# A change to a kernel

A Trainium2 kernel in Tile. Each change is traced through the code before it is run; then its result is given, and at the end why.

## The inputs

The reference program's inputs, by name, type and shape:

~~~text
L0_attn_x: float32 [8, 1024, 256]
L0_attn_w_qkva: float32 [768, 256]
L0_attn_gamma: float32 [256]
L0_ffn_router_w: float32 [256, 8]
L0_ffn_w0_kernel: float32 [8, 256, 1368]
L0_ffn_w1_kernel: float32 [8, 256, 1368]
L0_ffn_wo_kernel: float32 [8, 1368, 256]
~~~

## The kernel

This version passes the check below. Parts that the changes do not touch are left out, as marked.

~~~python
from contextlib import ExitStack
import concourse.bass as bass
import concourse.tile as tile
from concourse import mybir
from concourse.masks import make_identity, make_upper_triangular
from concourse._compat import with_exitstack
FP = mybir.dt.float32
I32 = mybir.dt.int32
BF = mybir.dt.bfloat16
AF = mybir.ActivationFunctionType
ALU = mybir.AluOpType
AX = mybir.AxisListType
@with_exitstack
def kernel_body(
    ctx: ExitStack,
    tc: tile.TileContext,
    x: bass.AP,
    w_qkva: bass.AP,
    gamma: bass.AP,
    router_w: bass.AP,
    w0: bass.AP,
    w1: bass.AP,
    wo: bass.AP,
    out: bass.AP,
):
    nc = tc.nc
    P = 128
    B, N, D = x.shape
    NE, _, H = w0.shape
    KC = D // P
    G, S = B, N
    CAP = (int(2.0 * S / NE) + 3) // 4 * 4
    NH = CAP // P
    U = 512
    UT = U // P
    UPG = S // U
    TPG = S // P
    NC_H = -(-H // P)
    HS = [min(P, H - c * P) for c in range(NC_H)]
    HF = H // P
    EPS = 1e-5
    GB = 2
    NB = G // GB
    T = GB * TPG
    UB = GB * UPG
    NS = -(-NC_H // 2)
    SW = [min(2 * P, H - s * 2 * P) for s in range(NS)]
    const = ctx.enter_context(tc.tile_pool(name="const", bufs=1))
    wpool = ctx.enter_context(tc.tile_pool(name="weights", bufs=8))
    pa = ctx.enter_context(tc.tile_pool(name="tokens", bufs=1))
    pg = ctx.enter_context(tc.tile_pool(name="gate", bufs=1))
    route = ctx.enter_context(tc.tile_pool(name="route", bufs=2))
    pb = ctx.enter_context(tc.tile_pool(name="experts", bufs=2))
    dram = ctx.enter_context(tc.tile_pool(name="dram", bufs=1, space=bass.MemoryType.DRAM))
    psum = ctx.enter_context(tc.tile_pool(name="psum", bufs=1, space=bass.MemoryType.PSUM))
    def bank(tag, name):
        return psum.tile([P, 512], FP, tag=tag, name=name, bufs=1)
    def ps_a(name):
        return bank("aside", name)
    turn = [0]
    def ps_first(name):
        turn[0] += 1
        return bank(("z", "y0", "pa", "y1", "pb", "y2", "y3")[turn[0] % 7], name)
    gam = const.tile([P, KC], FP, tag="gam", name="gam")
    nc.scalar.dma_start(gam, gamma.rearrange("(c p) -> p c", p=P))
    wr = const.tile([P, KC, NE], FP, tag="wr", name="wr")
    nc.scalar.dma_start(wr, router_w.rearrange("(c p) e -> p c e", p=P))
    wq_sb = [pb.tile([P, 3, D], FP, tag="xc", name=f"wq_{i}", bufs=2) for i in range(2)]
    def load_x(u):
        b, hf = divmod(u, UPG)
        t = pa.tile([P, UT, D], FP, tag="xt", name=f"xt{u}", bufs=4)
        nc.sync.dma_start(t, x[b, hf * U : (hf + 1) * U, :].rearrange("(i p) d -> p i d", p=P))
        return t
    def load_w(b, e, s):
        lo, w = s * 2 * P, SW[s]
        a = wpool.tile([P, 2, KC, 2 * P], FP, tag="w01", name=f"w01_{b}_{e}_{s}", bufs=7)
        nc.sync.dma_start(a[:, 0, :, :w], w0[e, :, lo : lo + w].rearrange("(k p) h -> p k h", p=P))
        nc.sync.dma_start(a[:, 1, :, :w], w1[e, :, lo : lo + w].rearrange("(k p) h -> p k h", p=P))
        return a
    def load_wo(b, e, s):
        lo, w = s * 2 * P, SW[s]
        o = wpool.tile([P, 2, D], FP, tag="wo", name=f"wo_{b}_{e}_{s}")
        if w == 2 * P:
            nc.sync.dma_start(o, wo[e, lo : lo + w, :].rearrange("(c p) d -> p c d", p=P))
        else:
            nc.sync.dma_start(o[:w, 0, :], wo[e, lo : lo + w, :])
        return o
# ... lines 88 to 95 left out
    ident = const.tile([P, P], FP, tag="ident", name="ident")
    make_identity(nc, ident)
    before = const.tile([P, P], FP, tag="before", name="before")
    make_upper_triangular(nc, before, val=1.0, diag=False)
    ones = const.tile([P, P], FP, tag="ones", name="ones")
    nc.gpsimd.memset(ones, 1.0)
    slots = const.tile([P, CAP], BF, tag="slots", name="slots")
    nc.gpsimd.iota(slots, pattern=[[1, CAP]], base=0, channel_multiplier=0,
                   allow_small_or_imprecise_dtypes=True)
    desc = const.tile([P, NE], FP, tag="desc", name="desc")
    nc.gpsimd.iota(desc, pattern=[[-1, NE]], base=NE, channel_multiplier=0,
                   allow_small_or_imprecise_dtypes=True)
    rows = const.tile([P, 2, TPG], FP, tag="rows", name="rows")
# ... lines 109 to 112 left out
    power = const.tile([P, 2, UT], FP, tag="power", name="power")
    nc.gpsimd.memset(power, -0.5)
    wT = const.tile([P, KC, 3 * D], FP, tag="wT", name="wT")
    for k in range(KC):
        for half in range(2):
            pw = ps_first(f"pw_{k}_{half}")
            for c in range(3):
                nc.tensor.transpose(
                    pw[:, c * P : (c + 1) * P],
                    wq_sb[half][:, c, k * P : (k + 1) * P],
                    ident,
                )
            nc.scalar.activation(
                wT[:, k, half * 3 * P : (half + 1) * 3 * P], pw[:, : 3 * P],
                AF.Copy, scale=gam[:, k : k + 1],
            )
    xn_d = [dram.tile([S, D], FP, tag=f"xn{g}", name=f"xn{g}") for g in range(G)]
    y_d = [dram.tile([NE * CAP, D], FP, tag=f"y{g}", name=f"y{g}") for g in range(G)]
    x1_d = [dram.tile([U, D], FP, tag=f"x1{u}", name=f"x1{u}") for u in range(G * UPG)]
    logits, gates, yrow, tok = {}, {}, {}, {}
    def moments(t, src, nm, half):
        if half == 0:
            t["st"] = pa.tile([P, UT, 6], FP, tag="bst", name=f"bst_{nm}", bufs=2)
            t["mv"] = pa.tile([P, UT, 2], FP, tag="bmv", name=f"bmv_{nm}", bufs=3)
        for i in range(half * UT // 2, (half + 1) * UT // 2):
            nc.vector.bn_stats(t["st"][:, i, :], src[:, i, :])
            nc.vector.bn_aggr(t["mv"][:, i, :], t["st"][:, i, :])
        if half == 1:
            k = 2 if nm[0] == "a" else 1
            r = t["r"] = pa.tile([P, k, UT], FP, tag=f"r{k}", name=f"r_{nm}", bufs=3)
            nc.gpsimd.tensor_scalar(r[:, 0, :], t["mv"][:, :, 1], EPS, None, ALU.add)
            if k == 2:
                nc.gpsimd.tensor_scalar(r[:, 1, :], t["mv"][:, :, 1], 1e-37, None, ALU.max)
            nc.gpsimd.tensor_tensor(r, r, power[:, :k, :], ALU.pow)
    def scale_rows(dst, src, mv, rs):
        for i in range(UT):
            nc.vector.tensor_scalar(
                dst[:, i, :], src[:, i, :], mv[:, i, 0:1], rs[:, i : i + 1],
                ALU.subtract, ALU.mult,
            )
    def to_channels(dst, src, k, nm, ps):
        pt = ps(f"pt_{nm}_{k}")
        for i in range(UT):
            nc.tensor.transpose(
                pt[:, i * P : (i + 1) * P], src[:, i, k * P : (k + 1) * P], ident
            )
        nc.scalar.copy(dst[:, k, :], pt)
    mid_front = []
    alone = [True]
    carry, last_choice = {}, {}
    def unit_steps(u, ps):
        b, hf = divmod(u, UPG)
        t = {}
        def first_moments(half):
            if half == 0:
                for later in (u, u + 1):
                    if later < G * UPG and later not in xts:
                        xts[later] = load_x(later)
            moments(t, xts[u], f"a{u}", half)
        def first_norm():
            r, mv = t["r"], t["mv"]
            sc = pa.tile([P, UT], FP, tag="sc", name=f"sc_{u}", bufs=2)
            nc.vector.scalar_tensor_tensor(
                sc, r[:, 0, :], 1e12 * float(D) ** 0.5, r[:, 1, :], ALU.mult, ALU.min
            )
            t["h"] = pa.tile([P, UT, D], FP, tag="h", name=f"h_{u}")
# ... lines 179 to 181 left out
            off = pa.tile([P, UT], FP, tag="off", name=f"off_{u}", bufs=2)
# ... lines 183 to 188 left out
        def h_channels(k):
            if k == 0:
                t["hT"] = pa.tile([P, KC, U], FP, tag="hT", name=f"hT_{u}", bufs=2)
            to_channels(t["hT"], t["h"], k, f"h{u}", ps)
        def project(c, nm):
            pp = ps(f"p{nm}_{u}_{c}")
            for k in range(KC):
                nc.tensor.matmul(
                    pp, lhsT=wT[:, k, c * P : (c + 1) * P], rhs=t["hT"][:, k, :],
                    start=(k == 0), stop=(k == KC - 1),
                )
            return pp
        def gate_a(c):
            ap = project(2 * KC + c, "a")
            at = pa.tile([P, U], FP, tag="at", name=f"at_{u}_{c}", bufs=2)
            nc.scalar.activation(at, ap, AF.Tanh, scale=0.5)
            i = nc.gpsimd.tensor_scalar(at, at, 0.5, 0.5, ALU.mult, ALU.add)
            if u == UB - 1:
                mid_front.append(i)
            t["at", c] = at
        def scan(c):
            kvp = project(KC + c, "kv")
            y = pa.tile([P, U], FP, tag=f"y{c}", name=f"y_{u}_{c}", bufs=2)
            first = 0.0 if hf == 0 else carry[c][:, U - 1 : U]
            nc.vector.tensor_tensor_scan(y, t["at", c], kvp, first, ALU.mult, ALU.add)
            carry[c] = y
        def mix(c):
            if c == 0:
                t["oT"] = pa.tile([P, KC, U], FP, tag="oT", name=f"oT_{u}")
            qp = project(c, "q")
            nc.vector.tensor_tensor(t["oT"][:, c, :], qp, carry[c], ALU.mult)
        def to_tokens(j):
            po = ps(f"po_{u}_{j}")
            for i in range(2):
                for c in range(KC):
                    nc.tensor.transpose(
                        po[:, i * D + c * P : i * D + (c + 1) * P],
                        t["oT"][:, c, (2 * j + i) * P : (2 * j + i + 1) * P],
                        ident,
                    )
            xs = xts[u][:, 2 * j : 2 * j + 2, :].rearrange("p i d -> p (i d)")
            nc.vector.tensor_tensor(xs, po, xs, ALU.add)
        def second_moments(half):
            if half == 0:
                nc.sync.dma_start(x1_d[u].rearrange("(i p) d -> p i d", p=P), xts[u])
            moments(t, xts[u], f"f{u}", half)
        def second_norm():
            xn = pa.tile([P, UT, D], FP, tag="xn", name=f"xn_{u}", bufs=1)
            scale_rows(xn, xts.pop(u), t["mv"], t["r"][:, 0, :])
            nc.sync.dma_start(
                xn_d[b][hf * U : (hf + 1) * U, :].rearrange("(i p) d -> p i d", p=P), xn
            )
            t["xn"] = xn
        def x_channels(k):
            if k == 0:
                t["xnT"] = pa.tile([P, KC, U], FP, tag="xnT", name=f"xnT_{u}")
            to_channels(t["xnT"], t["xn"], k, f"x{u}", ps)
        def router():
            blk, ub = divmod(u, UB)
            if ub == 0:
                logits[blk] = route.tile([P, T, NE], FP, tag="logits", name=f"logits{blk}", bufs=1)
# ... lines 250 to 261 left out
        def each(f):
            return [lambda c=c: f(c) for c in range(KC)]
# ... lines 264 to 268 left out
    def gate_steps(n):
        V = nc.vector
        tt = V.tensor_tensor
        v = {}
        def over_e(a):
            return a.unsqueeze(2).to_broadcast([P, T, NE])
        def ten(tag, shape):
            v[tag] = pg.tile(shape, FP, tag=tag, name=f"{tag}_{n}")
            return v[tag]
        def softmax():
            gates[n] = route.tile([P, 2, T], FP, tag="gates", name=f"gates{n}", bufs=3)
            yrow[n] = route.tile([P, 2, T], I32, tag="yrow", name=f"yrow{n}", bufs=3)
            tok[n] = route.tile([P, GB, NH, NE], I32, tag="tok", name=f"tok{n}", bufs=2)
            L = logits[n]
            raw = ten("raw", [P, T, NE])
            red = ten("red", [P, T])
            V.tensor_reduce(red, L, AX.X, ALU.max)
            tt(raw, L, over_e(red), ALU.subtract)
            nc.scalar.activation(raw, raw, AF.Exp)
        def softmax_sum():
            raw, red = v["raw"], v["red"]
            V.tensor_reduce(red, raw, AX.X, ALU.add)
            V.reciprocal(red, red)
            tt(raw, raw, over_e(red), ALU.mult)
# ... lines 293 to 308 left out
        def counts():
            m = v["m"]
            mg = m.rearrange("p r (g j) e -> p r g j e", g=GB)
            mc = ten("mc", [P, 2, GB, TPG + 1, NE])
            V.memset(mc[:, :, :, 0, :], 0.0)
            for j in range(TPG):
                tt(mc[:, :, :, j + 1, :], mc[:, :, :, j, :], mg[:, :, :, j, :], ALU.add)
            v["mc"] = mc
# ... lines 317 to 331 left out
        def places():
# ... lines 333 to 350 left out
            if n == NB - 1:
# ... lines 352 to 357 left out
                last_pos = route.tile([P, T], FP, tag="last_pos", name="last_pos", bufs=1)
                last_gate = route.tile([P, T], FP, tag="last_gate", name="last_gate", bufs=1)
# ... lines 360 to 367 left out
            tn = pg.tile([P, 2, T, 2, NE], BF, tag="tn", name=f"tn_{n}")
# ... lines 369 to 380 left out
        def one_hot(gl, part):
            pos = v["pos"]
            for q in range(part * 8, part * 8 + 8):
                r, j = divmod(q, TPG)
                t = gl * TPG + j
                at = pg.tile([P, CAP], BF, tag="oneh", name=f"oneh_{n}_{gl}_{q}", bufs=16)
                V.tensor_scalar(at, slots, pos[:, r, t : t + 1], None, ALU.is_equal)
                hot[gl, q] = at
        def tokens(gl):
# ... lines 390 to 402 left out
            td = pg.tile([P, NH, NE], FP, tag="td", name=f"td_{n}_{gl}")
# ... lines 404 to 410 left out
    def combine_steps(n):
        xs, rows_of, spare = {}, {}, []
        def spare_rows():
            r = []
            for pool, tag, k in ((pb, "xc", 2), (pa, "h", 1), (pa, "oT", 1), (pb, "yT", 1)):
                for i in range(k):
                    t = pool.tile([P, UT, D], FP, tag=tag, name=f"far_{tag}_{i}", bufs=k)
                    r += [t[:, q, :] for q in range(UT)]
            for tag in ("y0", "y1"):
                for i in range(2):
                    t = pa.tile([P, 2, D], FP, tag=tag, name=f"far_{tag}_{i}", bufs=2)
                    r += [t[:, q, :] for q in range(2)]
            return r + [
                pb.tile([P, D], FP, tag="yg", name=f"far_yg_{i}", bufs=4) for i in range(4)
            ]
        def fetch(u, i):
            b, hf = divmod(u, UPG)
            if i == 0:
                if n == NB - 1:
                    xs[u] = pa.tile([P, UT, D], FP, tag="xt", name=f"xc{u}", bufs=4)
                    late_rows[u] = xs[u]
                    if u == n * UB:
                        spare.extend(spare_rows())
                else:
                    xs[u] = pb.tile([P, UT, D], FP, tag="xc", name=f"xc{u}", bufs=2)
                nc.sync.dma_start(xs[u], x1_d[u].rearrange("(i p) d -> p i d", p=P))
            t = (u - n * UB) * UT + i
            n_rows = (NE - (n == NB - 1)) * CAP
            rows_of[u, i] = []
            for r in range(2):
                if n == NB - 1:
                    yg = spare.pop(0)
                else:
                    yg = pb.tile([P, D], FP, tag="yg", name=f"yg_{u}_{i}_{r}", bufs=4)
                nc.gpsimd.indirect_dma_start(
                    out=yg, out_offset=None, in_=y_d[b][:n_rows, :],
                    in_offset=bass.IndirectOffsetOnAxis(ap=yrow[n][:, r, t : t + 1], axis=0),
                )
                rows_of[u, i].append(yg)
        def add(u, i, vector=True):
            b, hf = divmod(u, UPG)
            t = (u - n * UB) * UT + i
            for r, yg in enumerate(rows_of.pop((u, i))):
                gate, row = gates[n][:, r, t : t + 1], xs[u][:, i, :]
                if vector:
                    nc.vector.scalar_tensor_tensor(row, yg, gate, row, ALU.mult, ALU.add)
                else:
                    nc.gpsimd.tensor_scalar(yg, yg, gate, None, ALU.mult)
                    nc.gpsimd.tensor_tensor(row, row, yg, ALU.add)
            if i == UT - 1 and n < NB - 1:
                nc.sync.dma_start(
                    out[b, hf * U : (hf + 1) * U, :].rearrange("(i p) d -> p i d", p=P),
                    xs.pop(u),
                )
        return [(lambda u=u, i=i: fetch(u, i), lambda u=u, i=i, **k: add(u, i, **k))
                for u in range(n * UB, (n + 1) * UB) for i in range(UT)]
    late_rows, places_of = {}, {}
    def last_expert_steps():
        lo = (NB - 1) * UB
        def by_token(u, j):
            at = pa.tile([P, 2, CAP], FP, tag="at", name=f"sent_{u}_{j}", bufs=2)
            for i in range(2):
                t = (u - lo) * UT + 2 * j + i
                nc.vector.tensor_scalar(
                    at[:, i, :], slots, last_choice["pos"][:, t : t + 1], last_choice["gate"][:, t : t + 1],
                    ALU.is_equal, ALU.mult,
                )
            places_of[u, j] = at
        def by_slot(u, j):
            if j == 0:
                places_of[u] = pa.tile(
                    [P, NH, U], FP, tag=("hT", "hT", "xn", "xnT")[u - lo], name=f"places_{u}",
                    bufs=(2, 2, 1, 1)[u - lo]
                )
            pt = ps_a(f"pt_s{u}_{j}")
            for i in range(2):
                for hh in range(NH):
                    nc.tensor.transpose(
                        pt[:, (hh * 2 + i) * P : (hh * 2 + i + 1) * P],
                        places_of[u, j][:, i, hh * P : (hh + 1) * P], ident,
                    )
            nc.scalar.copy(
                places_of[u][:, :, 2 * j * P : (2 * j + 2) * P],
                pt.rearrange("p (h s) -> p h s", h=NH),
            )
        return [f for u in range(lo, lo + UB) for j in range(2)
                for f in (lambda u=u, j=j: by_token(u, j), lambda u=u, j=j: by_slot(u, j))]
    def add_last_expert(u, ot):
        b, hf = divmod(u, UPG)
        for j in range(2):
            pc = bank(("z", "pa", "pb", "aside")[(2 * u + j) % 4], f"pc_{u}_{j}")
            for i in range(2):
                for hh in range(NH):
# ... lines 504 to 508 left out
            xs = late_rows[u][:, 2 * j : 2 * j + 2, :].rearrange("p i d -> p (i d)")
            nc.vector.tensor_tensor(xs, pc, xs, ALU.add)
            r0 = hf * U + j * 2 * P
            nc.sync.dma_start(
                out[b, r0 : r0 + 2 * P, :].rearrange("(i p) d -> p i d", p=P),
                late_rows[u][:, 2 * j : 2 * j + 2, :],
            )
    units = [(n, e) for n in range(NB) for e in range(NE)]
    sets = [(n, e, s) for n, e in units for s in range(NS)]
    w01, wos, sums, inputs, cols, tbs = {}, {}, {}, {}, {}, {}
    def gather_unit(n, e):
        xs = []
        for q in range(GB * NH):
            gl, hh = divmod(q, NH)
            xg = pb.tile([P, D], FP, tag="xg", name=f"xg_{n}_{e}_{q}", bufs=4)
            nc.gpsimd.indirect_dma_start(
                out=xg, out_offset=None, in_=xn_d[n * GB + gl][:, :],
                in_offset=bass.IndirectOffsetOnAxis(ap=tok[n][:, gl, hh, e : e + 1], axis=0),
            )
            xs.append(xg)
        inputs[n, e] = xs
    def input_channels(n, e, k):
        if k == 0:
            cols[n, e] = pb.tile([P, KC, GB, CAP], FP, tag="xT", name=f"xT_{n}_{e}")
        pt = ps_a(f"px_{n}_{e}_{k}")
        for q in range(UT):
            nc.tensor.transpose(
                pt[:, q * P : (q + 1) * P], inputs[n, e][q][:, k * P : (k + 1) * P], ident
            )
        nc.vector.tensor_copy(cols[n, e][:, k, :, :].rearrange("p g s -> p (g s)"), pt)
    def column_sums(n, e, half):
        xT = cols[n, e]
        b11, b12, b21, b22 = xT[:, 0, 0], xT[:, 0, 1], xT[:, 1, 0], xT[:, 1, 1]
        if half == 0:
            tbs[n, e] = pb.tile([P, 4, CAP], FP, tag="tb", name=f"tb_{n}_{e}")
        tb = tbs[n, e]
        t1, t2, t3, t4 = (tb[:, i, :] for i in range(4))
        V = nc.vector
        if half == 0:
            V.tensor_tensor(t1, b12, b11, ALU.subtract)
            V.tensor_tensor(t2, b22, t1, ALU.subtract)
            return
        V.tensor_tensor(t3, b22, b12, ALU.subtract)
        V.tensor_tensor(t4, b21, t2, ALU.subtract)
        cols[n, e] = b11, b21, b22, t1, t2, t3, t4
    def row_sums(j):
        n, e, s = sets[j]
        w = SW[s]
        (a11, a12), (a21, a22) = [[w01[j][:, r, k, :w] for k in range(KC)] for r in range(2)]
        sb = pb.tile([P, 4, 2 * P], FP, tag="sb", name=f"sb_{n}_{e}_{s}")
        s1, s2, s3, s4 = (sb[:, i, :w] for i in range(4))
        eng = nc.vector if j >= len(sets) - NS + 2 else nc.gpsimd
        eng.tensor_tensor(s1, a21, a22, ALU.add)
        eng.tensor_tensor(s2, s1, a11, ALU.subtract)
        eng.tensor_tensor(s3, a11, a21, ALU.subtract)
        eng.tensor_tensor(s4, a12, s2, ALU.subtract)
        sums[j] = a11, a12, a22, s1, s2, s3, s4
    osums, osums_of = {}, set()
    def plain(n, e):
        return n == NB - 1 and e >= NE - 2
    def out_sums(j):
        n, e, s = sets[j]
        if s == NS - 1 or plain(n, e):
            return
        a11, a12, a21, a22 = [
            wos[j][:, k, i * P : (i + 1) * P] for i in range(2) for k in range(2)
        ]
        so = pb.tile([P, 4, P], FP, tag="so", name=f"so_{n}_{e}_{s}", bufs=2)
        s1, s2, s3, s4 = (so[:, i, :] for i in range(4))
        eng = nc.gpsimd
        eng.tensor_tensor(s1, a21, a22, ALU.add)
        eng.tensor_tensor(s2, s1, a11, ALU.subtract)
        eng.tensor_tensor(s3, a11, a21, ALU.subtract)
        eng.tensor_tensor(s4, a12, s2, ALU.subtract)
        osums[j] = a11, a12, a22, s1, s2, s3, s4
        osums_of.add(j)
    class Set:
        def __init__(self, j):
            self.j = j
            self.n, self.e, self.s = sets[j]
            self.nq = min(2, NC_H - 2 * self.s)
            self.hs = HS[2 * self.s]
            self.wide = slice(0, self.nq * CAP)
            self.a = sums.pop(j)
            self.b = cols[self.n, self.e]
        def mm(self, ps, a, b, first):
            hs = self.hs
            for i in range(self.nq):
                nc.tensor.matmul(
                    ps[:hs, i * CAP : (i + 1) * CAP], lhsT=a[:, i * hs : (i + 1) * hs], rhs=b,
                    start=first and i == 0, stop=True, skip_group_check=True,
                )
        def ten(self, tag, nm, bufs):
            t = pb.tile([P, 2 * CAP], FP, tag=tag, name=f"{nm}_{self.n}_{self.e}_{self.s}", bufs=bufs)
            return t[: self.hs, self.wide]
        def cut(self, ps):
            return ps[: self.hs, self.wide]
    ys = {}
    def keep_output(n, e, gl, ps):
        ot = pb.tile([P, NH, D], FP, tag="ot", name=f"ot_{n}_{e}_{gl}")
        nc.scalar.copy(ot.rearrange("p h d -> p (h d)"), ps)
        if (n, e) == units[-1]:
            ys[gl] = ot
            return
        nc.sync.dma_start(
            y_d[n * GB + gl][e * CAP : (e + 1) * CAP, :].rearrange("(h p) d -> p h d", p=P), ot
        )
    def outputs(st, part):
        gl, hh = divmod(part, 2)
        n, e, s, hs = st.n, st.e, st.s, st.hs
        if part % 2 == 0 and s == 0:
            ys[n, e, gl] = bank(f"y{gl}", f"py_{n}_{e}_{gl}")
        po = ys[n, e, gl]
        for i in range(st.nq):
            nc.tensor.matmul(
                po[:, hh * D : (hh + 1) * D],
                lhsT=st.hid[:hs, gl, i, hh * P : (hh + 1) * P], rhs=wos[st.j][:hs, i, :],
                start=(s == 0 and hh == 0 and i == 0), stop=True, skip_group_check=True,
            )
        if part % 2 == 1 and s == NS - 1:
            keep_output(n, e, gl, ys.pop((n, e, gl)))
    ACC = {"p1": (0, 0), "p6": (0, 1), "p2": (1, 0), "p3": (1, 1), "p7": (2, 0), "p5": (2, 1),
           "p4": (3, 0), "x": (3, 1)}
    def add_product(st, name, lhsT, rhs):
        n, e = st.n, st.e
        i, half = ACC[name]
        fresh = (n, e, i) not in ys
        if fresh:
            ys[n, e, i] = bank(f"y{i}", f"acc_{n}_{e}_{i}")
        nc.tensor.matmul(
            ys[n, e, i][:, half * CAP : (half + 1) * CAP], lhsT=lhsT, rhs=rhs,
            start=fresh, stop=True, skip_group_check=True,
        )
    def hid_sums(st):
        b11, b12, b21, b22 = [st.hid[:, g, k, :] for k in range(2) for g in range(2)]
        tw = pb.tile([P, 4, CAP], FP, tag="tw", name=f"tw_{st.n}_{st.e}_{st.s}", bufs=1)
        t1, t2, t3, t4 = (tw[:, i, :] for i in range(4))
        V = nc.vector
        V.tensor_tensor(t1, b12, b11, ALU.subtract)
        V.tensor_tensor(t2, b22, t1, ALU.subtract)
        V.tensor_tensor(t3, b22, b12, ALU.subtract)
        V.tensor_tensor(t4, b21, t2, ALU.subtract)
        st.t = t1, t2, t3, t4
    def out_work(st):
        if st is None:
            return [], [], []
        parts = [lambda q=q: outputs(st, q) for q in range(4)]
        if plain(st.n, st.e):
            return parts[:2], [], parts[2:]
        if st.s == NS - 1:
            def one(name, g, i):
                hs = st.hs
                add_product(st, name, wos[st.j][:hs, 0, i * P : (i + 1) * P], st.hid[:hs, g, 0, :])
            return (
                [lambda: one("p2", 0, 0), lambda: one("p3", 0, 1)],
                [lambda: one("p4", 1, 0), lambda: one("x", 1, 1)], [],
            )
        a11, a12, a22, s1, s2, s3, s4 = osums.pop(st.j)
        b11, b21, b22 = st.hid[:, 0, 0, :], st.hid[:, 0, 1, :], st.hid[:, 1, 1, :]
        def prod(name):
            t1, t2, t3, t4 = st.t if name in ("p5", "p6", "p7", "p3") else [None] * 4
            add_product(st, name, *{
                "p1": (a11, b11), "p2": (a12, b21), "p6": (s2, t2), "p5": (s1, t1),
                "p7": (s3, t3), "p4": (s4, b22), "p3": (a22, t4),
            }[name])
        f = {k: (lambda k=k: prod(k)) for k in ACC if k != "x"}
        early = [f["p1"], f["p2"]]
        late = [f["p6"], f["p7"], f["p5"], f["p3"], f["p4"]]
        if st.s == 0:
            return [], [], early + late
        return early, [], late
    yts = {}
    def join_outputs(st):
        n, e = st.n, st.e
        V = nc.vector
        acc = {k: ys[n, e, i] for k, (i, half) in ACC.items()}
        halves = [acc[k].rearrange("p (h s) -> p h s", h=2) for k in ("p1", "p2", "p7", "p4")]
        u = pb.tile([P, 3, CAP], FP, tag="u", name=f"u_{n}_{e}", bufs=1)
        yt = pb.tile([P, 2, GB, CAP], FP, tag="yT", name=f"yT_{n}_{e}", bufs=1)
        nc.scalar.copy(u[:, 0, :], halves[0][:, 0, :])
        V.tensor_tensor(u[:, 1, :], u[:, 0, :], halves[0][:, 1, :], ALU.add)
        V.tensor_tensor(u[:, 2, :], u[:, 1, :], halves[2][:, 0, :], ALU.add)
        V.tensor_tensor(yt[:, :, 0, :], u[:, 0::2, :], halves[1], ALU.add)
        V.tensor_tensor(
            yt[:, :, 1, :], u[:, 1:3, :],
            halves[2][:, 1:2, :].to_broadcast([P, 2, CAP]), ALU.add,
        )
        V.tensor_tensor(yt[:, :, 1, :], yt[:, :, 1, :], halves[3], ALU.add)
        for i in range(4):
            ys.pop((n, e, i))
        yts[n, e] = yt
    def output_rows(n, e, gl):
        pt = ps_a(f"pt_y{n}_{e}_{gl}")
        for hh in range(NH):
            for i in range(2):
                nc.tensor.transpose(
                    pt[:, hh * D + i * P : hh * D + (i + 1) * P],
                    yts[n, e][:, i, gl, hh * P : (hh + 1) * P], ident,
                )
        keep_output(n, e, gl, pt)
    def first_sum(st):
        st.c12 = st.ten("cg", "c12", 3)
        nc.vector.tensor_tensor(st.c12, st.snap1, st.cut(st.pb), ALU.add)
    def first_gate(st):
        nc.scalar.activation(st.c12, st.c12, AF.Gelu_apprx_tanh)
    def second_gate(st):
        h22 = st.h2[: st.hs, 1, st.wide]
        nc.vector.tensor_tensor(h22, h22, st.c12, ALU.mult)
    def run_set(j, last, pump, between):
        V, A = nc.vector, nc.scalar
        st = Set(j)
        a11, a12, a22, s1, s2, s3, s4 = st.a
        b11, b21, b22, t1, t2, t3, t4 = st.b
        nm = f"{st.n}_{st.e}_{st.s}"
        z, p_a, p_b = bank("z", f"z_{nm}"), bank("pa", f"pa_{nm}"), bank("pb", f"pb_{nm}")
        st.pb = p_b
        st.hid = pb.tile([P, GB, 2, CAP], FP, tag="hid", name=f"hid_{nm}", bufs=3)
        st.h2 = st.hid.rearrange("p g c s -> p g (c s)")
        zz = st.cut(z)
        early, middle, late = out_work(last)
        st.mm(z, a11, b11, True)
        snap0 = st.ten("snap", "sn0", 4)
        A.copy(snap0, zz)
        if last:
            first_gate(last)
        st.mm(p_a, a12, b21, True)
        c11 = st.ten("cg", "c11", 3)
        V.tensor_tensor(c11, snap0, st.cut(p_a), ALU.add)
        if last:
            second_gate(last)
        for f in early:
            f()
        st.mm(z, s2, t2, False)
        st.snap1 = st.ten("snap", "sn1", 4)
        A.copy(st.snap1, zz)
        A.activation(c11, c11, AF.Gelu_apprx_tanh)
        if last and last.j in osums_of:
            hid_sums(last)
        st.mm(p_b, s1, t1, True)
        between()
        st.mm(z, s3, t3, False)
        snap2 = st.ten("snap", "sn2", 4)
        A.copy(snap2, zz)
        V.tensor_tensor(st.h2[: st.hs, 1, st.wide], snap2, st.cut(p_b), ALU.add)
        for f in middle:
            f()
        pump()
        for f in late[:-4]:
            f()
        st.mm(z, a22, t4, False)
        V.tensor_tensor(st.h2[: st.hs, 0, st.wide], zz, c11, ALU.mult)
        for f in late[-4:]:
            f()
        st.mm(p_b, s4, b22, False)
        first_sum(st)
        if last and last.s == NS - 1 and not plain(last.n, last.e):
            join_outputs(last)
        pump()
        return st
    def blend(*lists):
        order = [((i + 0.5) / len(a), k, f) for k, a in enumerate(lists) for i, f in enumerate(a)]
        return [f for _, _, f in sorted(order, key=lambda x: x[:2])]
    def token_steps(banks):
        parts = {u: unit_steps(u, banks) for u in range(G * UPG)}
        lists, steps, gate = [], list(parts[0][0]), []
        for u in range(G * UPG + 1):
            now = []
            if u < G * UPG:
                now.append(parts[u][1])
            if u > 0 and u != UB:
                now.append(parts[u - 1][2])
            if u + 1 < G * UPG:
                now.append(parts[u + 1][0])
            if u == UB:
                lists.append(steps + parts[u - 1][2] + gate_steps(0))
                steps = []
            if gate:
                now.append(gate)
            steps += blend(*now)
            if gate or u == UB + 1:
                lists.append(steps)
                steps, gate = [], []
            if u > UB and u % UB == 0:
                gate = gate_steps(u // UB - 1)
        lists.append(steps + gate)
        return lists
    AHEAD = 6
    def load_set(j):
        if j < len(sets):
            w01[j] = load_w(*sets[j])
    def load_out(j):
        if j < len(sets):
            wos[j] = load_wo(*sets[j])
    token_work = token_steps(lambda name: ps_first(name) if alone[0] else ps_a(name))
    with tc.manual_schedule(engines={mybir.EngineType.SP}):
        for j in range(AHEAD):
            load_set(j)
            load_out(j)
        for f in token_work[0]:
            f()
        gather_unit(0, 0)
        for k in range(KC):
            input_channels(0, 0, k)
        for half in range(2):
            column_sums(0, 0, half)
        with tc.issue_after(mid_front[0].ins):
            row_sums(0)
        for f in token_work[1]:
            f()
    alone[0] = False
    PUMPS = 2 * NE * NS
    with tc.manual_schedule():
        last, late = None, [[] for _ in range(UB)]
        for n in range(NB):
            plan = {}
            if n + 1 < NB:
                steps = token_work[n + 2]
                for i, f in enumerate(steps):
                    plan.setdefault(i * (PUMPS - 8) // len(steps), []).append(f)
                plan.setdefault(PUMPS - 7, []).append(lambda n=n: gather_unit(n + 1, 0))
            if n > 0:
                for i, (fetch, add) in enumerate(combine_steps(n - 1)):
                    plan.setdefault(9 + 5 * i, []).append(fetch)
                    plan.setdefault(min(11 + 5 * i, PUMPS - 1), []).append(add)
            if n == NB - 1:
                for i, f in enumerate(last_expert_steps()):
                    plan.setdefault(8 + 2 * i, []).append(f)
                for i, (fetch, add) in enumerate(combine_steps(n)):
                    k = PUMPS - 2 * NS + 2 + i * 10 // 16
                    plan.setdefault(k, []).append(fetch)
                    if k + 5 < PUMPS - 2:
                        plan.setdefault(k + 5, []).append(add)
                    else:
                        late[i // UT].append(add)
            at = [0]
            def pump():
                for f in plan.pop(at[0], []):
                    f()
                j, half = at[0] // 2 + n * NE * NS, at[0] % 2
                e, s = at[0] // (2 * NS), j % NS
                nxt = (n, e + 1) if e + 1 < NE else (n + 1, 0)
                if nxt in units:
                    if half == 0 and s == 0 and e + 1 < NE:
                        gather_unit(*nxt)
                    if s == (4, 5)[1 - half]:
                        column_sums(*nxt, 1 - half)
                at[0] += 1
            def between():
                q = at[0] // 2
                e, s = q // NS, q % NS
                nxt = (n, e + 1) if e + 1 < NE else (n + 1, 0)
                if s in (3, 4) and nxt in units:
                    input_channels(*nxt, s - 3)
                before = (n, e - 1) if e > 0 else (n - 1, NE - 1)
                if s in (1, 2) and before in yts:
                    output_rows(*before, s - 1)
                    if s == 2:
                        yts.pop(before)
            for j in range(n * NE * NS, (n + 1) * NE * NS):
                if j + 1 < len(sets):
                    row_sums(j + 1)
                out_sums(j)
                st = run_set(j, last, pump, between)
                load_set(j + AHEAD)
                load_out(j + AHEAD)
                last = st
        first_gate(last)
        second_gate(last)
        for part in range(4):
            outputs(last, part)
        for i, u in enumerate(range((NB - 1) * UB, NB * UB)):
            for q, f in enumerate(late[i]):
                f(vector=q % 2 == 0)
            add_last_expert(u, ys[u // UPG - (NB - 1) * GB])
_INS = ['L0_attn_x', 'L0_attn_w_qkva', 'L0_attn_gamma', 'L0_ffn_router_w',
        'L0_ffn_w0_kernel', 'L0_ffn_w1_kernel', 'L0_ffn_wo_kernel']
_OUTS = [((8, 1024, 256), 'float32')]
def kernel(**inputs):
# ... lines 887 to 893 left out
    for name in _INS:
        a = _np.ascontiguousarray(inputs[name])
        arrays[f"in_{name}_dram"] = a
        args.append(nc.dram_tensor(f"in_{name}_dram", a.shape, _mybir.dt.from_np(a.dtype), kind="ExternalInput").ap())
    for i, (shape, dtype) in enumerate(_OUTS):
        dt = _mybir.dt.from_np(_np.dtype(dtype))
        args.append(nc.dram_tensor(f"out_{i}_dram", shape, dt, kind="ExternalOutput").ap())
    with _tile.TileContext(nc) as tc:
        kernel_body(tc, *args)
    r = _run(nc, [arrays], core_ids=[0])
    got = tuple(r.results[0][f"out_{i}_dram"] for i in range(len(_OUTS)))
    return got[0]
~~~

## The check

Each version is built for the chip and then run in the instruction-level simulator with its race detector on. The run must end, and the outputs must be finite and agree with the reference within bounds. A version can fail by a data race, a semaphore race, a deadlock, NaN or inf, wrong values, a read of memory that it has not written, or a refusal by the build. The simulator fills memory that was never written with NaN and refuses most reads of bytes that still belong to an earlier tile. Tile gives a tile its slot at its first write; tiles of one tag take their slots in the order in which the code first writes them, while other ready work may be reordered; a deadlock over slots is found when the kernel is built. The race detector takes semaphore waits and drains, with what follows from them, as order. Queue order serves between TensorE's matmuls and transposes, except in the row-tile case below; on another engine it does not order a compute instruction's write after an earlier compute instruction's read, whatever the distance. It also counts as data races, when nothing orders them, two engines on one PSUM bank and 32-partition quadrant, reads included; two matmuls from different row tiles of one tiling mode into one bank and quadrant; and two Pool instructions in which different Q7 cores both read or both write the same 16 partitions, the cores being counted from each operand's start partition. A wait on an engine's compute instruction covers its earlier compute instructions. Most reads of SBUF or PSUM bytes last written under another tensor's name are refused, padding included.

## Change 1, to the kernel above

~~~diff
--- before.py
+++ after.py
@@ -46,7 +46,7 @@
     NS = -(-NC_H // 2)
     SW = [min(2 * P, H - s * 2 * P) for s in range(NS)]
     const = ctx.enter_context(tc.tile_pool(name="const", bufs=1))
-    wpool = ctx.enter_context(tc.tile_pool(name="weights", bufs=8))
+    wpool = ctx.enter_context(tc.tile_pool(name="weights", bufs=7))
     pa = ctx.enter_context(tc.tile_pool(name="tokens", bufs=1))
     pg = ctx.enter_context(tc.tile_pool(name="gate", bufs=1))
     route = ctx.enter_context(tc.tile_pool(name="route", bufs=2))
@@ -73,7 +73,7 @@
         return t
     def load_w(b, e, s):
         lo, w = s * 2 * P, SW[s]
-        a = wpool.tile([P, 2, KC, 2 * P], FP, tag="w01", name=f"w01_{b}_{e}_{s}", bufs=7)
+        a = wpool.tile([P, 2, KC, 2 * P], FP, tag="w01", name=f"w01_{b}_{e}_{s}", bufs=6)
         nc.sync.dma_start(a[:, 0, :, :w], w0[e, :, lo : lo + w].rearrange("(k p) h -> p k h", p=P))
         nc.sync.dma_start(a[:, 1, :, :w], w1[e, :, lo : lo + w].rearrange("(k p) h -> p k h", p=P))
         return a
@@ -535,20 +535,19 @@
             nc.tensor.transpose(
                 pt[:, q * P : (q + 1) * P], inputs[n, e][q][:, k * P : (k + 1) * P], ident
             )
-        nc.vector.tensor_copy(cols[n, e][:, k, :, :].rearrange("p g s -> p (g s)"), pt)
+        nc.scalar.copy(cols[n, e][:, k, :, :].rearrange("p g s -> p (g s)"), pt)
     def column_sums(n, e, half):
         xT = cols[n, e]
         b11, b12, b21, b22 = xT[:, 0, 0], xT[:, 0, 1], xT[:, 1, 0], xT[:, 1, 1]
         if half == 0:
             tbs[n, e] = pb.tile([P, 4, CAP], FP, tag="tb", name=f"tb_{n}_{e}")
         tb = tbs[n, e]
-        t1, t2, t3, t4 = (tb[:, i, :] for i in range(4))
+        t1, t3, t2, t4 = (tb[:, i, :] for i in range(4))
         V = nc.vector
         if half == 0:
-            V.tensor_tensor(t1, b12, b11, ALU.subtract)
-            V.tensor_tensor(t2, b22, t1, ALU.subtract)
+            V.tensor_tensor(tb[:, :2, :], xT[:, :, 1], xT[:, 0], ALU.subtract)
             return
-        V.tensor_tensor(t3, b22, b12, ALU.subtract)
+        V.tensor_tensor(t2, b22, t1, ALU.subtract)
         V.tensor_tensor(t4, b21, t2, ALU.subtract)
         cols[n, e] = b11, b21, b22, t1, t2, t3, t4
     def row_sums(j):
@@ -563,7 +562,7 @@
         eng.tensor_tensor(s3, a11, a21, ALU.subtract)
         eng.tensor_tensor(s4, a12, s2, ALU.subtract)
         sums[j] = a11, a12, a22, s1, s2, s3, s4
-    osums, osums_of = {}, set()
+    osums = {}
     def plain(n, e):
         return n == NB - 1 and e >= NE - 2
     def out_sums(j):
@@ -581,7 +580,6 @@
         eng.tensor_tensor(s3, a11, a21, ALU.subtract)
         eng.tensor_tensor(s4, a12, s2, ALU.subtract)
         osums[j] = a11, a12, a22, s1, s2, s3, s4
-        osums_of.add(j)
     class Set:
         def __init__(self, j):
             self.j = j
@@ -639,55 +637,46 @@
             ys[n, e, i][:, half * CAP : (half + 1) * CAP], lhsT=lhsT, rhs=rhs,
             start=fresh, stop=True, skip_group_check=True,
         )
-    def hid_sums(st):
+    def hid_sums(st, half):
         b11, b12, b21, b22 = [st.hid[:, g, k, :] for k in range(2) for g in range(2)]
-        tw = pb.tile([P, 4, CAP], FP, tag="tw", name=f"tw_{st.n}_{st.e}_{st.s}", bufs=1)
-        t1, t2, t3, t4 = (tw[:, i, :] for i in range(4))
         V = nc.vector
-        V.tensor_tensor(t1, b12, b11, ALU.subtract)
+        if half == 0:
+            st.tw = pb.tile([P, 4, CAP], FP, tag="tw", name=f"tw_{st.n}_{st.e}_{st.s}", bufs=2)
+            V.tensor_tensor(st.tw[:, :2, :], st.hid[:, 1], st.hid[:, :, 0], ALU.subtract)
+            return
+        t1, t3, t2, t4 = (st.tw[:, i, :] for i in range(4))
         V.tensor_tensor(t2, b22, t1, ALU.subtract)
-        V.tensor_tensor(t3, b22, b12, ALU.subtract)
         V.tensor_tensor(t4, b21, t2, ALU.subtract)
         st.t = t1, t2, t3, t4
     def out_work(st):
-        if st is None:
-            return [], [], []
-        parts = [lambda q=q: outputs(st, q) for q in range(4)]
         if plain(st.n, st.e):
-            return parts[:2], [], parts[2:]
+            return [lambda q=q: outputs(st, q) for q in range(4)]
         if st.s == NS - 1:
             def one(name, g, i):
                 hs = st.hs
                 add_product(st, name, wos[st.j][:hs, 0, i * P : (i + 1) * P], st.hid[:hs, g, 0, :])
-            return (
-                [lambda: one("p2", 0, 0), lambda: one("p3", 0, 1)],
-                [lambda: one("p4", 1, 0), lambda: one("x", 1, 1)], [],
-            )
+            return [lambda: one("p2", 0, 0), lambda: one("p3", 0, 1),
+                    lambda: one("p4", 1, 0), lambda: one("x", 1, 1)]
         a11, a12, a22, s1, s2, s3, s4 = osums.pop(st.j)
         b11, b21, b22 = st.hid[:, 0, 0, :], st.hid[:, 0, 1, :], st.hid[:, 1, 1, :]
-        def prod(name):
-            t1, t2, t3, t4 = st.t if name in ("p5", "p6", "p7", "p3") else [None] * 4
-            add_product(st, name, *{
-                "p1": (a11, b11), "p2": (a12, b21), "p6": (s2, t2), "p5": (s1, t1),
-                "p7": (s3, t3), "p4": (s4, b22), "p3": (a22, t4),
-            }[name])
-        f = {k: (lambda k=k: prod(k)) for k in ACC if k != "x"}
-        early = [f["p1"], f["p2"]]
-        late = [f["p6"], f["p7"], f["p5"], f["p3"], f["p4"]]
-        if st.s == 0:
-            return [], [], early + late
-        return early, [], late
+        t1, t2, t3, t4 = st.t
+        return [lambda p=p: add_product(st, *p) for p in (
+            ("p1", a11, b11), ("p2", a12, b21), ("p4", s4, b22), ("p7", s3, t3),
+            ("p6", s2, t2), ("p5", s1, t1), ("p3", a22, t4),
+        )]
     yts = {}
-    def join_outputs(st):
-        n, e = st.n, st.e
+    def join_outputs(n, e, part):
         V = nc.vector
         acc = {k: ys[n, e, i] for k, (i, half) in ACC.items()}
         halves = [acc[k].rearrange("p (h s) -> p h s", h=2) for k in ("p1", "p2", "p7", "p4")]
-        u = pb.tile([P, 3, CAP], FP, tag="u", name=f"u_{n}_{e}", bufs=1)
+        if part == 0:
+            u = yts["u"] = pb.tile([P, 3, CAP], FP, tag="u", name=f"u_{n}_{e}", bufs=1)
+            nc.scalar.copy(u[:, 0, :], halves[0][:, 0, :])
+            V.tensor_tensor(u[:, 1, :], u[:, 0, :], halves[0][:, 1, :], ALU.add)
+            V.tensor_tensor(u[:, 2, :], u[:, 1, :], halves[2][:, 0, :], ALU.add)
+            return
+        u = yts.pop("u")
         yt = pb.tile([P, 2, GB, CAP], FP, tag="yT", name=f"yT_{n}_{e}", bufs=1)
-        nc.scalar.copy(u[:, 0, :], halves[0][:, 0, :])
-        V.tensor_tensor(u[:, 1, :], u[:, 0, :], halves[0][:, 1, :], ALU.add)
-        V.tensor_tensor(u[:, 2, :], u[:, 1, :], halves[2][:, 0, :], ALU.add)
         V.tensor_tensor(yt[:, :, 0, :], u[:, 0::2, :], halves[1], ALU.add)
         V.tensor_tensor(
             yt[:, :, 1, :], u[:, 1:3, :],
@@ -714,7 +703,7 @@
     def second_gate(st):
         h22 = st.h2[: st.hs, 1, st.wide]
         nc.vector.tensor_tensor(h22, h22, st.c12, ALU.mult)
-    def run_set(j, last, pump, between):
+    def run_set(j, last, due, pump, between):
         V, A = nc.vector, nc.scalar
         st = Set(j)
         a11, a12, a22, s1, s2, s3, s4 = st.a
@@ -725,44 +714,54 @@
         st.hid = pb.tile([P, GB, 2, CAP], FP, tag="hid", name=f"hid_{nm}", bufs=3)
         st.h2 = st.hid.rearrange("p g c s -> p g (c s)")
         zz = st.cut(z)
-        early, middle, late = out_work(last)
+        work = [f for o in due for f in out_work(o)]
+        summed = last and last.s < NS - 1 and not plain(last.n, last.e)
+        joined = units[units.index((st.n, st.e)) - 1] if st.s == 1 and j > NS else None
+        if joined and plain(*joined):
+            joined = None
+        def products(share):
+            for _ in range(min(len(work), share)):
+                work.pop(0)()
+        more = 2 * (len(due) > 1)
         st.mm(z, a11, b11, True)
         snap0 = st.ten("snap", "sn0", 4)
         A.copy(snap0, zz)
         if last:
             first_gate(last)
+        products(2 + more)
         st.mm(p_a, a12, b21, True)
         c11 = st.ten("cg", "c11", 3)
         V.tensor_tensor(c11, snap0, st.cut(p_a), ALU.add)
         if last:
             second_gate(last)
-        for f in early:
-            f()
+        if st.s == 1:
+            products(2)
         st.mm(z, s2, t2, False)
         st.snap1 = st.ten("snap", "sn1", 4)
         A.copy(st.snap1, zz)
         A.activation(c11, c11, AF.Gelu_apprx_tanh)
-        if last and last.j in osums_of:
-            hid_sums(last)
+        products(1 + more)
+        if joined:
+            join_outputs(*joined, 0)
         st.mm(p_b, s1, t1, True)
-        between()
+        pump()
         st.mm(z, s3, t3, False)
         snap2 = st.ten("snap", "sn2", 4)
         A.copy(snap2, zz)
         V.tensor_tensor(st.h2[: st.hs, 1, st.wide], snap2, st.cut(p_b), ALU.add)
-        for f in middle:
-            f()
-        pump()
-        for f in late[:-4]:
-            f()
+        if summed:
+            hid_sums(last, 0)
+        products(2)
+        between()
         st.mm(z, a22, t4, False)
         V.tensor_tensor(st.h2[: st.hs, 0, st.wide], zz, c11, ALU.mult)
-        for f in late[-4:]:
-            f()
+        products(8)
         st.mm(p_b, s4, b22, False)
         first_sum(st)
-        if last and last.s == NS - 1 and not plain(last.n, last.e):
-            join_outputs(last)
+        if summed:
+            hid_sums(last, 1)
+        if joined:
+            join_outputs(*joined, 1)
         pump()
         return st
     def blend(*lists):
@@ -792,7 +791,7 @@
                 gate = gate_steps(u // UB - 1)
         lists.append(steps + gate)
         return lists
-    AHEAD = 6
+    AHEAD = 5
     def load_set(j):
         if j < len(sets):
             w01[j] = load_w(*sets[j])
@@ -816,9 +815,13 @@
         for f in token_work[1]:
             f()
     alone[0] = False
+    def due_in(st):
+        if plain(st.n, st.e):
+            return max(st.j + 1, len(sets) - 2 * NS + 2)
+        return st.j + 2
     PUMPS = 2 * NE * NS
     with tc.manual_schedule():
-        last, late = None, [[] for _ in range(UB)]
+        last, pending, late = None, [], [[] for _ in range(UB)]
         for n in range(NB):
             plan = {}
             if n + 1 < NB:
@@ -828,8 +831,8 @@
                 plan.setdefault(PUMPS - 7, []).append(lambda n=n: gather_unit(n + 1, 0))
             if n > 0:
                 for i, (fetch, add) in enumerate(combine_steps(n - 1)):
-                    plan.setdefault(9 + 5 * i, []).append(fetch)
-                    plan.setdefault(min(11 + 5 * i, PUMPS - 1), []).append(add)
+                    plan.setdefault(13 + i * 14 // 3, []).append(fetch)
+                    plan.setdefault(15 + i * 14 // 3, []).append(add)
             if n == NB - 1:
                 for i, f in enumerate(last_expert_steps()):
                     plan.setdefault(8 + 2 * i, []).append(f)
@@ -860,22 +863,26 @@
                 if s in (3, 4) and nxt in units:
                     input_channels(*nxt, s - 3)
                 before = (n, e - 1) if e > 0 else (n - 1, NE - 1)
-                if s in (1, 2) and before in yts:
-                    output_rows(*before, s - 1)
-                    if s == 2:
+                if s in (2, 5) and before in yts:
+                    output_rows(*before, s // 5)
+                    if s == 5:
                         yts.pop(before)
             for j in range(n * NE * NS, (n + 1) * NE * NS):
                 if j + 1 < len(sets):
                     row_sums(j + 1)
-                out_sums(j)
-                st = run_set(j, last, pump, between)
+                if j > 0:
+                    out_sums(j - 1)
+                due = [o for o in pending if due_in(o) <= j]
+                pending = pending[len(due):]
+                last = run_set(j, last, due, pump, between)
+                pending.append(last)
                 load_set(j + AHEAD)
                 load_out(j + AHEAD)
-                last = st
         first_gate(last)
         second_gate(last)
-        for part in range(4):
-            outputs(last, part)
+        for o in pending:
+            for part in range(4):
+                outputs(o, part)
         for i, u in enumerate(range((NB - 1) * UB, NB * UB)):
             for q, f in enumerate(late[i]):
                 f(vector=q % 2 == 0)
~~~

### Trace

1. The diff, in order.
 - `weights` pool `bufs` 8→7: only tag `wo` takes this default in the printed code. Tag `w01` 7→6.
 - `input_channels`: the copy out of bank `aside` moves from VectorE to ScalarE.
 - `column_sums`: `tb` planes reordered to t1, t3, t2, t4, with one two-plane subtract.
 - `osums_of` removed.
 - `hid_sums`: split in halves, same plane order, `tw` bufs 1→2.
 - `out_work`: one flat list in a new order.
 - `join_outputs`: split in two parts, with `u` kept in `yts["u"]`.
 - `run_set`: takes `due`; `pump` and `between` swap places; products are paced.
 - `AHEAD` 6→5; `due_in` and `pending` are new.
 - Combine plan indices change; `output_rows` moves to s 2 and 5; `out_sums(j - 1)`; the tail runs over `pending`.

2. Sizes. The output gives B=8, S=1024, D=256, so KC=2, UPG=2, TPG=8, NB=4, UB=4. `input_channels` walks UT=4 entries of GB*NH, so NH=2, CAP=256 and NE=8. The tests on s 4 and 5 fit NS=6, whose last set has one chunk (`o[:w, 0, :]`). So there are 192 sets and PUMPS=96. Unit 6 of n=3 is j 180..185 and unit 7 is 186..191.

3. `column_sums`: `V.tensor_tensor(tb[:, :2, :], xT[:, :, 1], xT[:, 0], ALU.subtract)`. xT is [P, k, g, CAP]. `xT[:, :, 1]` is (b12, b22) and `xT[:, 0]` is (b11, b12). Plane 0 is b12-b11 = t1, and plane 1 is b22-b12 = t3. The unpack `t1, t3, t2, t4` agrees. All shapes are [P,2,256] and all operands start at partition 0, so the two SBUF inputs share a start quadrant.

4. `hid_sums`: hid is [P, g, k, CAP], with b12 = (g1,k0) and b21 = (g0,k1). `st.hid[:, 1]` is (b12, b22) and `st.hid[:, :, 0]` is (b11, b12). These give t1 and t3 again, although the axes are swapped relative to xT. Only s<5 sets come here, with all 128 rows written, so the full-partition read meets no unwritten rows.

5. Is `st.t` set before `out_work` reads it? At j=2, `due` is [set 0], since `due_in` gives j+2. `hid_sums(last, 0)` and `(last, 1)` for set 0 ran in run_set(1). `osums.pop(0)` needs `out_sums(0)`, which ran in iteration 1 through `out_sums(j - 1)`. Both precede. In the middle, at j=100, set 98 is in the same position.

6. Is `due` always a prefix of `pending`? `due_in` gives 178→180, 179→181, 180→182, 181→182, 182→183, ..., 190→191, 191→192. It is monotone, so `pending[len(due):]` drops the right entries. The tail has only set 191, after both gates.

7. Can a plain product run before `second_gate(last)`? For 183..191 `due` holds only `last`, and `products(2 + more)` comes right after `first_gate`. `more`=0, so parts 0 and 1 go. These read `st.hid[:hs, 0, ...]`, while `second_gate` rewrites `h2[..., 1, ...]`, so group 0 is final. At j=182 `more`=2 and four run, all of set 180, whose second gate ran in run_set(181). Set 181's parts follow `second_gate`.

8. Are all products out before the join? At s=1, where a join runs, `due` is the previous unit's s=5 set with four items. `products(2)` and then `if st.s == 1: products(2)` empty the list before `join_outputs(*joined, 0)`. Sets of seven items take 2, 1, 2 and up to 8. At j=181, set 179's four go first and then (3,5) joins. Where a join runs, unit s=0 products wait for s=2, after part 1 has popped `ys`. At j=1 the guard `j > NS` avoids index -1. At j=187 `joined` is plain, so it becomes None.

9. PSUM flags under the new order p1, p2, p4, p7, p6, p5, p3: the first write in banks y0, y1, y3, y2 comes from p1, p2, p4, p7 with `start=fresh`. Then p6, p5 and p3 touch the other halves without start, and x does the same later. The Trainium skill's PSUM page says `first_mm` clears the bits of the whole bank and a later write overwrites where the bit is clear. Each second half therefore starts by overwriting. No second start falls into an open bank.

10. Part 0 reads `halves[0]` and `halves[2]`, and stores `u`; part 1 pops it and uses all four halves before `ys.pop`. The early return leaves `ys` alone. `yts["u"]` cannot match `before`, which is a tuple.

11. The swap of `pump` and `between`. `between` uses `at[0] // 2`; after the first pump `at` is odd and q is unchanged. At s=3 and 4 the channels are written. Column half 0 comes in the second pump of s=4, after `between`, and half 1 in the first pump of s=5. For the next n, `gather_unit(n + 1, 0)` is at pump 89, q=44, s=2, before s=3.

12. `output_rows`: `yts` is filled at the end of s=1 and read at s=2 (`2 // 5` = 0) and s=5 (1), then popped. The next `yT` tile is written at s=1 of the next unit, so its single slot is free by program order. Expert 7's rows are stored between pumps 10 and 11; the first fetch of the earlier block is at pump 13. The last fetch is 13+70=83 and the last add is 85, below 96.

13. The final block takes `spare_rows` at pump 86 (j=187, first pump). The `xc` and `yg` tiles of combine(2) end at 85. The last `yT` use is at j=185. Expert 6's rows need set 185's outputs, due at 186: 2, 1, 2 items finish before pump 85, so they precede the fetch.

14. Slots.
 - w01: after run_set(j), j+5 needs the slot of j-1 among six; its matmuls ended in run_set(j-1).
 - wo: j+5 takes the slot of j-2 among seven; its last products are in run_set(j), just above the load. `out_sums(j-1)` reads j-1, still live. Set 180, due at 182, fits exactly.
 - hid, three: j, j-1, j-2.
 - so, two: written for j-1 while j-2 is read.
 - tw, two: j-1 written while j-2 is read.

 Every wait points backward in the written order, so no slot cycle forms.

15. yg: each fetch takes two of four, and the add two pumps later comes before the next fetch, at least four pumps on. Gates with three buffers hold n-1, n, n+1; combine(n-2) ended one block earlier.

16. ScalarE copying PSUM to SBUF is a legal access. The `aside` tile is released by that reader before the next transpose. The PSUM page makes two engines on one bank a collision, and Tile orders accesses of one tile and of successive tiles of a slot. SBUF changes by -4096 (w01), -2048 (wo), +4096 (tw) bytes per partition, which is a shrink. PSUM tags remain eight.

17. Names: `osums_of` has no remaining use; `due_in`, `pending` and `products` are defined before use. `first_norm`, `gate_steps`, `kernel`, `places`, `router`, `tokens`, `unit_steps` and `add_last_expert` are partly unseen, and `positions` and `top` wholly, but the printed interfaces are unchanged.

18. Weighing: no fault was found. The riskiest new access is a plain product reading `hid` before `second_gate`. It is closed by `products(2 + more)`, with `more` nonzero only at j=182, where set 180 is already gated. The tightest slot is `wo`, exactly seven live. The forecast is a pass.

Verdict before the run: it passes the check (chance of passing: 88 in 100).

### Result

The version passed the check. It also gave the right result on a Trainium2 chip.

## Why change 1 passed

A near version deadlocked:

~~~text
DeadlockException: Deadlock detected!
Tile far_xc_1_15898 (needed by I-15939, InstDMACopy from kernel.py::445) is waiting for a slot of tag 'xc' of pool 'experts' (bufs=2); all of that tag's slots are held by far_xc_0_15897, xc11_15477.
If the tiles on a line above must be live at the same time, raise bufs= for their tag or give some of them another tag.
  line 908, in kernel: with _tile.TileContext(nc) as tc:
~~~

From that version to this one:

~~~diff
--- before.py
+++ after.py
@@ -735,5 +735,5 @@
         if last:
             second_gate(last)
-        if joined:
+        if st.s == 1:
             products(2)
         st.mm(z, s2, t2, False)
@@ -832,6 +832,6 @@
             if n > 0:
                 for i, (fetch, add) in enumerate(combine_steps(n - 1)):
-                    plan.setdefault(13 + 5 * i, []).append(fetch)
-                    plan.setdefault(min(15 + 5 * i, PUMPS - 1), []).append(add)
+                    plan.setdefault(13 + i * 14 // 3, []).append(fetch)
+                    plan.setdefault(15 + i * 14 // 3, []).append(add)
             if n == NB - 1:
                 for i, f in enumerate(last_expert_steps()):
~~~

The deciding place is the handover of the `xc` slots in the last block. `spare_rows` makes `far_xc_0` and `far_xc_1` under the tag `xc` of `pb`, with two slots. Combine(n) starts at pump 96 - 12 + 2 = 86; each fetch pops two rows, so the four rows of `far_xc_0` go at i = 0 and 1, those of `far_xc_1` begin at i = 2, and `far_xc_1` is first written at 86 + 2*10//16 = 87. The slot it needs belongs to `xc11`, the last tile of combine(2).

Here `13 + i * 14 // 3` puts the last fetch (i = 15) at 83 and the last add, with its store of `xc11`, at 85. All uses of `xc11` precede 87 in the written order.

The near version used `13 + 5 * i`: last fetch at 88, last add at 90. The gather at 87 then waits for a slot that only work written after it can release, on a manually scheduled order. The message says exactly this: `far_xc_1` waits while `far_xc_0` and `xc11` hold both slots. The rule, that on a manually scheduled order a slot's release must not depend on work behind its next claimant on that engine, comes from the message and the code.

The kernel before the change had its last add at 86, appended to that pump's list ahead of combine(3)'s fetch.

The trace in hindsight. Step 13 decided it: it sets the `xc` and `yg` end at 85 against `spare_rows` at 86, and step 12 has the last fetch at 83 and add at 85. Recounting agrees.

One figure is false. Step 13 says "2, 1, 2 items finish before pump 85": set 185 is plain and gives four items, so 2, 1 and 1 run; they do finish before pump 85. Step 10 is also wrong in a detail: part 1 of `join_outputs` uses `halves[1]`, `halves[2]` and `halves[3]`, not all four, as `halves[0]` is read only in part 0; the order before `ys.pop` still holds.

Step 14 says every wait points backward; the build bears that out, as Tile found no cycle. The unseen bodies of step 17 carried no part of the argument.

To carry over. When a plan of pumps is restretched, compute the last pump that uses each pooled tile and compare it with the first pump at which another stage claims a slot of the same tag, counting the order of entries within one pump.
